# A change to a kernel

A Trainium2 kernel in raw Bass. Each change is traced through the code before it is run; then its result is given, and at the end why.

## The inputs

The reference program's inputs, by name, type and shape:

~~~text
L0_attn_a_x: float32 [1, 2048, 128]
L0_attn_a_W_K: float32 [16, 64, 128]
L0_attn_a_W_Q: float32 [16, 64, 128]
L0_attn_a_W_V: float32 [16, 64, 128]
L0_attn_a_W_O: float32 [128, 1024]
L0_attn_b_w_qkv: float32 [384, 128]
L0_attn_b_b_qkv: float32 [384]
L0_attn_b_w_out: float32 [128, 128]
L0_attn_b_b_out: float32 [128]
L0_ffn_w_red: float32 [128, 16]
L0_ffn_wg: float32 [8, 16]
L0_ffn_w1: float32 [8, 128, 512]
L0_ffn_b1: float32 [8, 512]
L0_ffn_w2: float32 [8, 512, 128]
L0_ffn_b2: float32 [8, 128]
~~~

## The kernel

This version passes the check below. Parts that the changes do not touch are left out, as marked.

~~~python
from contextlib import ExitStack
import concourse.bass as bass
from concourse import mybir
F32 = mybir.dt.float32
F32R = mybir.dt.float32r
BF16 = mybir.dt.bfloat16
I32 = mybir.dt.int32
U32 = mybir.dt.uint32
ALU = mybir.AluOpType
ACT = mybir.ActivationFunctionType
AX = mybir.AxisListType
P = 128
BANK = 512
MASKED = -1e30
LN_EPS = 1e-5
class Shapes:
    def __init__(self, x, w_k, w_g, w_1):
        self.T, self.D = x.shape[1], x.shape[2]
        self.H, self.DH = w_k.shape[0], w_k.shape[1]
        self.NT = self.T // P
        self.NC = self.T // BANK
        self.TPC = BANK // P
        self.PAIRS = self.H * self.DH // P
# ... lines 24 to 30 stand in the diff
    pool.affine_select(out=tile, in_=tile, compare_op=ALU.not_equal, fill=1.0, base=0,
                       pattern=[[-1, P]], channel_multiplier=1).then_inc(ready, 1)
RING = 5
TURNED = 4
def attention_plan(PAIRS, NT, NC, TPC):
    STEPS = NT // 2
    ROWS = 4 * STEPS
    def row(u):
# ... lines 39 to 76 left out
        last = ("act", "exp", p, 4 * j + 3, n - 1)
# ... lines 78 to 113 left out
    for s, (_, after) in steps.items():
        for a in after:
            opens[a].append(s)
    order = {e: [] for e in urgent}
    free_at = {e: 0.0 for e in urgent}
    can_start = {s: 0.0 for s in steps if not needs[s]}
    ended, running, banks, turns, last, now = set(), [], [], [None, None], None, 0.0
# ... lines 121 to 154 left out
def attention(nc, shp, keep, x_in, w_k, w_q, w_v, w_o, fetch):
    T, D, DH, NT, NC, TPC, PAIRS = shp.T, shp.D, shp.DH, shp.NT, shp.NC, shp.TPC, shp.PAIRS
    x, ident = keep["x"], keep["ident"]
    SCALE = float(DH) ** -0.5
    STEPS = NT // 2
    order, row, chunks, width, turned, fixer, run_of = attention_plan(PAIRS, NT, NC, TPC)
# ... lines 161 to 175 left out
    with ExitStack() as ctx:
        def sb(name, shape, dt=F32):
            return ctx.enter_context(nc.sbuf_tensor("at_" + name, shape, dt))
        sems = []
        def sem(name):
            sems.append(nc.alloc_semaphore("at_" + name))
            return sems[-1]
        ps = [ctx.enter_context(nc.psum_tensor(f"at_ps{i}", [P, BANK], F32)) for i in range(8)]
        ring = ps[:RING]
# ... lines 185 to 187 left out
        mv = keep["mv"]
        rstd = sb("rstd", [P, NT])
        xnT = sb("xnT", [D, T])
# ... lines 191 to 199 left out
        xn = prob[1][2][:, 0:NT * D].rearrange("p (t d) -> p t d", d=D)
# ... lines 201 to 210 left out
        s_stat, s_aggr, s_std, s_rstd, s_xn = (sem(n) for n in ("s_stat", "s_aggr", "s_std", "s_rstd", "s_xn"))
# ... lines 212 to 216 left out
        s_scale, s_fix = sem("s_scale"), {e: sem("s_fix_" + e) for e in ("pool", "dve")}
        s_turn = [sem(f"s_turn{h}") for h in range(2)]
        s_probT = [sem(f"s_probT{h}") for h in range(2)]
        s_value, s_zT, s_o, s_add, s_add2 = sem("s_value"), sem("s_zT"), sem("s_o"), sem("s_add"), sem("s_add2")
        N_SET = 4 * PAIRS // TPC + NC
        with nc.Block() as block:
            @block.sync
            def _(sp):
                sp.dma_start(x[:, :, :], x_in[0].rearrange("(t p) d -> p t d", p=P)).then_inc(s_xin, 16)
                for i, (n, w) in enumerate((("q", w_q), ("k", w_k), ("v", w_v))):
                    sp.dma_start(wnat[n], w.rearrange("h f d -> (h f) d").rearrange("(a p) d -> p a d", p=P)).then_inc(s_win[i], 16)
                sp.dma_start(wnat_o, w_o).then_inc(s_win[3], 16)
                for _, p, c in order["sp"]:
                    cols = slice(c * BANK, (c + 1) * BANK)
                    sp.wait_ge(s_lo, count_of["dve", "low", p, c, 1])
# ... lines 232 to 239 stand in the diff
                make_identity(pool, identb[:, :], s_c1, s_const)
                pool.memset(maskb[:, :], 0.0).then_inc(s_c2, 1)
                pool.wait_ge(s_c2, 1)
                pool.affine_select(out=maskb[:, :], in_=maskb[:, :], compare_op=ALU.is_ge, fill=MASKED, base=0,
                                   pattern=[[-1, P]], channel_multiplier=1).then_inc(s_const, 1)
                for it in order["pool"]:
                    kind, p, j = it[:3]
                    n, k, q = chunks(j), j % 2, STEPS * p + j
                    if kind == "gap":
                        pool.wait_ge(s_low, count_of["dve", "peak", p, j])
                        pool.tensor_tensor(gap[:, k, :, 0:n], low[:, k, :].unsqueeze(2).to_broadcast([P, 4, n]), nmax[:, k, :, 0:n],
                                           ALU.subtract).then_inc(s_gap, 1)
# ... lines 252 to 412 left out
            def _(pe):
# ... lines 414 to 440 left out
                for it in order["pe"]:
# ... lines 442 to 498 left out
                    elif kind == "vproject":
                        m = it[2]
                        free_bank(it)
                        for b in range(TPC):
                            t = m * TPC + b
                            last = pe.matmul(ring[use_of[it] % RING][:, b * P:(b + 1) * P], xnT[:, t * P:(t + 1) * P], wT["v"][:, p, :],
# ... lines 505 to 508 left out
def layernorm_steps(keep, shp, stats, mv, rstd, s_stat, s_aggr, s_std, s_rstd):
# ... lines 510 to 519 left out
    def on_scalar(act):
        act.wait_ge(s_aggr, shp.NT)
        act.activation(rstd[:, :], mv[:, :, 1], ACT.Sqrt, bias=keep["eps"][:, 0:1]).then_inc(s_std, 1)
    return on_vector, on_scalar
def skewed(eng, tiles, ring, offsets, emit):
    deepest = max(offsets.values())
    head = -(-(deepest + ring) // ring) * ring
    def peeled(steps):
        for n in steps:
            for stage, off in offsets.items():
                if 0 <= n - off < tiles:
                    emit(stage, 0, n - off)
    peeled(range(head))
    with eng.Fori(head // ring, tiles // ring) as turn:
        for phase in range(ring):
            for stage, off in offsets.items():
                emit(stage, turn, phase - off)
# ... lines 537 to 549 stand in the diff
        sems = []
        def sem(name):
            sems.append(nc.alloc_semaphore(tag + name))
            return sems[-1]
        ps = [ctx.enter_context(nc.psum_tensor(f"{tag}ps{i}", [P, BANK], F32)) for i in range(8)]
        stats, rstd, mv = sb("stats", [P, NT, 6]), sb("rstd", [P, NT]), keep["mv"]
# ... lines 556 to 632 stand in the diff
                def link(ins):
                    links[0] += 1
                    ins.then_inc(s_chain, 1)
                    dve.wait_ge(s_chain, links[0])
                def gate_weights(c):
                    if c == 0:
                        dve.wait_ge(s_wg, 16)
                        link(dve.tensor_tensor(wg2[:, :], wg[:, :], wg[:, :], ALU.mult))
                        dve.tensor_reduce(wgs[:, :], wg2[:, :], AX.X, ALU.add).then_inc(s_wgsq, 1)
                    elif c == 1:
                        dve.wait_ge(s_wgr, 1)
                        link(dve.tensor_scalar(wgr[:, :], wgr[:, :], 1e-4, None, ALU.max))
                        link(dve.reciprocal(wgr[:, :], wgr[:, :]))
                        dve.tensor_scalar(wgn[:, :], wg[:, :], wgr[:, 0:1], None, ALU.mult).then_inc(s_wgn, 1)
                    elif c == 2:
                        dve.wait_ge(s_wgTp, 1)
                        dve.tensor_copy(wredT[:, :], gateT_ps[:, 0:D])
                        dve.tensor_copy(wgnT[:, :], gateT_ps[:, D:D + E]).then_inc(s_wgT, 1)
                    else:
# ... lines 652 to 728 stand in the diff
            def _(act):
                for c in range(NC):
                    if not has_stats:
# ... lines 732 to 804 stand in the diff
    D, NT = shp.D, shp.NT
    HL, DL = shp.HL, D // shp.HL
    VX = HL * (DL + 1)
    OUTER = D * (DL + 1)
    EPS = 1e-6
    U = 2
    x, ident = keep["x"], keep["ident"]
    with ExitStack() as ctx:
        def sb(name, shape, dt=F32):
            return ctx.enter_context(nc.sbuf_tensor("li_" + name, shape, dt))
# ... lines 815 to 817 left out
        def sem(name):
            sems.append(nc.alloc_semaphore("li_" + name))
            return sems[-1]
        sums_ps = ctx.enter_context(nc.psum_tensor("li_sums", [P, 3 * BANK], F32))
        xT_ps, z_ps, qT_ps, st_ps, y_ps = (ctx.enter_context(nc.psum_tensor("li_" + n, [P, BANK], F32))
# ... lines 823 to 825 left out
        stats, mv, rstd = sb("stats", [P, NT, 6]), sb("mv", [P, NT, 2]), sb("rstd", [P, NT])
# ... lines 827 to 833 left out
        xn, xT = pair("xn", [P, D]), pair("xT", [D, P])
        neg, ex = pair("neg", [P, 2 * D]), pair("ex", [P, 2 * D])
# ... lines 836 to 839 left out
        den, o, oT = sb("den", [P, HL]), pair("o", [P, HL, DL]), pair("oT", [P, P])
        s_in, s_bias, s_bout = sem("s_in"), sem("s_bias"), sem("s_bout")
        s_c, s_const, s_init = sem("s_c"), sem("s_const"), sem("s_init")
        s_stat, s_aggr, s_std, s_rstd = sem("s_stat"), sem("s_aggr"), sem("s_std"), sem("s_rstd")
        s_wTp, s_wT, s_dcopy = sem("s_wTp"), sem("s_wT"), sem("s_dcopy")
        s_xn, s_xTp, s_xT, s_z, s_neg, s_ex, s_v, s_qk = (sem(n) for n in ("s_xn", "s_xTp", "s_xT", "s_z", "s_neg", "s_ex", "s_v", "s_qk"))
        s_outer, s_sums, s_prod, s_delta, s_fresh, s_state, s_inter = (
            sem(n) for n in ("s_outer", "s_sums", "s_prod", "s_delta", "s_fresh", "s_state", "s_inter"))
        s_qTp, s_qT, s_own, s_tot, s_den, s_rden, s_o, s_oTp, s_oT, s_out, s_xb, s_x = (
# ... lines 849 to 852 left out
        with nc.Block() as block:
# ... lines 854 to 877 left out
                def emit(stage, turn, c):
                    t, k = U * turn + c, c % U
                    if stage == "bias":
                        pool.wait_ge(s_xn, t + 1)
                        rows = x[:, bass.ds(t, 1), :].rearrange("p a d -> p (a d)")
                        pool.tensor_tensor(rows, rows, bo_all[:, :], ALU.add).then_inc(s_xb, 1)
                    elif stage == "state":
                        pool.wait_ge(s_dcopy, t + 1)
                        pool.tensor_tensor(fresh[k][:, :], mine[k][:, :], block_mask[:, :, :].rearrange("p h e -> p (h e)"), ALU.mult).then_inc(s_fresh, 1)
                        pool.wait_ge(s_fresh, t + 1)
                        if not first(turn, c):
                            pool.wait_ge(s_state, t)
                        pool.tensor_tensor(state[k][:, :], state[1 - k][:, :], fresh[k][:, :], ALU.add).then_inc(s_state, 1)
                    else:
                        pool.wait_ge(s_qk, t + 1)
                        pool.wait_ge(s_v, t + 1)
                        kk = qk[k][:, D:2 * D].rearrange("p (h d) -> p h d", d=DL).unsqueeze(3).to_broadcast([P, HL, DL, DL + 1])
                        vv = v1[k][:, :, :].unsqueeze(2).to_broadcast([P, HL, DL, DL + 1])
                        pool.tensor_tensor(outer[k][:, :, :, :], kk, vv, ALU.mult).then_inc(s_outer, 1)
# ... lines 897 to 940 left out
                def emit(stage, turn, c):
                    t, k = U * turn + c, c % U
                    if stage == "qT":
                        act.wait_ge(s_qTp, t + 1)
                        act.activation(qT[k][:, :], qT_ps[:, 0:P], ACT.Copy).then_inc(s_qT, 1)
                    elif stage == "delta":
                        act.wait_ge(s_delta, t + 1)
                        act.activation(mine[k][:, :], delta, ACT.Copy).then_inc(s_dcopy, 1)
                    elif stage == "xT":
                        act.wait_ge(s_xTp, t + 1)
                        act.activation(xT[k][:, :], xT_ps[:, 0:P], ACT.Copy).then_inc(s_xT, 1)
                    elif stage == "z":
                        act.wait_ge(s_z, t + 1)
                        act.activation(neg[k][:, :], z_ps[:, 0:2 * D], ACT.Relu, scale=-1.0).then_inc(s_neg, 1)
                        act.activation(v1[k][:, :, 0:DL], z_ps[:, 2 * D:3 * D].rearrange("p (h e) -> p h e", e=DL), ACT.Copy).then_inc(s_v, 1)
                        act.wait_ge(s_neg, t + 1)
                        act.activation(ex[k][:, :], neg[k][:, :], ACT.Exp, scale=-1.0).then_inc(s_ex, 1)
                    else:
                        act.wait_ge(s_oTp, t + 1)
                        act.activation(oT[k][:, :], oT_ps, ACT.Copy).then_inc(s_oT, 1)
                skewed(act, NT, U, {"qT": 2, "z": 1, "xT": 0, "delta": 2, "oT": 4}, emit)
            @block.tensor
            def _(pe):
# ... lines 964 to 970 left out
                def emit(stage, turn, c):
# ... lines 972 to 980 left out
                    elif stage == "sums":
# ... lines 982 to 988 left out
                        flat = outer[k][:, :, :, :].rearrange("p h d e -> p (h d e)")
                        for a in range(0, OUTER, BANK):
                            b = min(a + BANK, OUTER)
                            last = pe.matmul(sums_ps[:, a:b], upto[:, :], flat[:, a:b], start=True, stop=True)
# ... lines 993 to 997 left out
                    elif stage == "xT":
# ... lines 999 to 1001 left out
                        pe.transpose(xT_ps[:, 0:P], xn[k][:, :], ident[:, :]).then_inc(s_xTp, 1)
                    elif stage == "z":
# ... lines 1004 to 1007 left out
                        pe.matmul(z_ps[:, 0:3 * D], xT[k][:, :], wT[:, 0:3, :].rearrange("p a f -> p (a f)"), start=True, stop=False)
                        pe.matmul(z_ps[:, 0:3 * D], ones[:, :], b_row[:, :], start=False, stop=True).then_inc(s_z, 1)
                    else:
                        pe.wait_ge(s_o, t + 1)
                        if not first(turn, c):
                            pe.wait_ge(s_x, t)
                        pe.transpose(oT_ps, o[k][:, :, :].rearrange("p h e -> p (h e)"), ident[:, :]).then_inc(s_oTp, 1)
                skewed(pe, NT, U, {"y": 5, "qT": 2, "z": 1, "xT": 0, "sums": 2, "oT": 4}, emit)
# ... lines 1016 to 1025 stand in the diff
            dve.memset(keep["eps"][:, :], LN_EPS)
# ... lines 1027 to 1037 stand in the diff
            pool.iota(keep["prio"][:, :, :], pattern=[[0, NT], [-1, E]], base=E, channel_multiplier=0,
# ... lines 1039 to 1056 stand in the diff
                         f_w2[:, f * P:(f + 1) * P, :].rearrange("e p d -> p e d")).then_inc(keep["s_wall"], 16)
# ... lines 1058 to 1081 stand in the diff
            keep[n] = ctx.enter_context(nc.semaphore(n))
        fetch = prepare(nc, shp, keep, f_w1, f_b1, f_w2, f_b2, scratch_in)
        attention(nc, shp, keep, a_x, w_k, w_q, w_v, w_o, fetch)
        ffn(nc, shp, keep, "f0_", f_wred, f_wg, scratch_in[0], scratch_out[0], True)
        linear_attention(nc, shp, keep, b_wqkv, b_bqkv, b_wout, b_bout)
        ffn(nc, shp, keep, "f1_", f_wred, f_wg, scratch_in[1], scratch_out[1], False, out[0])
_INS = ['L0_attn_a_x', 'L0_attn_a_W_K', 'L0_attn_a_W_Q', 'L0_attn_a_W_V', 'L0_attn_a_W_O',
        'L0_attn_b_w_qkv', 'L0_attn_b_b_qkv', 'L0_attn_b_w_out', 'L0_attn_b_b_out',
        'L0_ffn_w_red', 'L0_ffn_wg', 'L0_ffn_w1', 'L0_ffn_b1', 'L0_ffn_w2', 'L0_ffn_b2']
_OUTS = [((1, 2048, 128), 'float32')]
def kernel(**inputs):
# ... lines 1093 to 1102 left out
    for i, (shape, dtype) in enumerate(_OUTS):
# ... lines 1104 to 1107 left out
    got = tuple(r.results[0][f"out_{i}_dram"] for i in range(len(_OUTS)))
    return got[0]
~~~

## The check

Each version is built for the chip and then run in the instruction-level simulator with its race detector on. The run must end, and the outputs must be finite and agree with the reference within bounds. A version can fail by a data race, a semaphore race, a deadlock, NaN or inf, wrong values, a read of memory that it has not written, or a refusal by the build. The simulator fills memory that was never written with NaN and refuses most reads of bytes that still belong to an earlier tile.

## Change 1, to the kernel above

~~~diff
--- before.py
+++ after.py
@@ -24,7 +24,7 @@
         self.HL = 16
         self.E, self.GD = w_g.shape
         self.FCH = w_1.shape[2] // P
-        self.SLOTS = -(-(self.NT + self.E - 1) // 4) * 4
+        self.SLOTS = self.NT + self.E - 1
 def make_identity(pool, tile, done, ready):
     pool.memset(tile, 0.0).then_inc(done, 1)
     pool.wait_ge(done, 1)
@@ -232,8 +232,8 @@
                     for h in range(2):
                         here, there = slice(DH * h, DH * (h + 1)), slice(DH * (1 - h), DH * (2 - h))
                         sp.dma_start(q_parts[h][there, :, cols].bitcast(F32), q_parts[h][here, :, cols].bitcast(F32)).then_inc(s_second[c], 16)
-                    if p == 0 and c == NC - 1:
-                        fetch(sp)
+                    if c == NC - 1:
+                        fetch(sp, p)
             @block.gpsimd
             def _(pool):
                 make_identity(pool, ident[:, :], s_c0, s_const)
@@ -537,13 +537,14 @@
     peeled(range(tiles, tiles + deepest))
 def static_tile(turn, c):
     return c if isinstance(turn, int) else None
-def ffn(nc, shp, keep, tag, w_red, w_g, scratch_in, scratch_out, has_stats, out=None):
+def ffn(nc, shp, keep, tag, w_red, w_g, scratch_in, scratch_out, has_stats, out=None, beside=None):
     T, D, NT, NC, TPC = shp.T, shp.D, shp.NT, shp.NC, shp.TPC
     E, GD, FCH, SLOTS = shp.E, shp.GD, shp.FCH, shp.SLOTS
-    x, ident, wall = keep["x"], keep["ident"], keep["wall"]
+    x, ident, wall, gate = keep["x"], keep["ident"], keep["wall"], keep["gate"]
     W1, W2, B1, B2 = keep["wall_cols"]
     WCOLS = keep["wall"].shape[2]
-    U = 4
+    U, LOADED = 4, 8
+    make_gate = has_stats
     with ExitStack() as ctx:
         def sb(name, shape, dt=F32):
             return ctx.enter_context(nc.sbuf_tensor(tag + name, shape, dt))
@@ -556,77 +557,87 @@
         xn, xnT = sb("xn", [P, NT, D + 1]), sb("xnT", [D, T])
         wred, wg = sb("wred", [D, GD]), sb("wg", [E, GD])
         wg2, wgs, wgr, wgn, wgnT = sb("wg2", [E, GD]), sb("wgs", [E, 1]), sb("wgr", [E, 1]), sb("wgn", [E, GD]), sb("wgnT", [GD, E])
-        wredT, gate = sb("wredT", [GD, D]), sb("gate", [D, E])
+        wredT = sb("wredT", [GD, D])
         lmax, sub, ex = sb("lmax", [P, NT]), sb("sub", [P, NT, E]), sb("ex", [P, NT, E])
         prio, best = sb("prio", [P, NT, E]), sb("best", [P, NT])
-        onehot = sb("onehot", [P, E, NT], BF16)
+        onehot = sb("onehot", [P, NC, E, TPC], BF16)
         den, score = sb("den", [P, NT]), sb("score", [P, NT])
-        cnt, incl, excl = sb("cnt", [P, E, NT]), sb("incl", [P, E, NT]), sb("excl", [P, E, NT])
-        over, tiles, ends, starts = sb("over", [P, E, NT]), sb("tiles", [P, E]), sb("ends", [P, E]), sb("starts", [P, E])
-        place, pos, pos_u = sb("place", [P, E, NT]), sb("pos", [P, NT]), sb("pos_u", [P, NT], U32)
-        passed, slot_f, slot_e = sb("passed", [1, SLOTS, E]), sb("slot_f", [1, SLOTS]), sb("slot_e", [1, SLOTS], I32)
-        xs = [sb(f"xs{k}", [P, D + 1]) for k in range(U)]
+        over, tiles, ends, gain = sb("over", [P, E, NT]), sb("tiles", [P, E]), sb("ends", [P, E]), sb("gain", [P, E])
+        place, pos, pos_u = sb("place", [P, NC, E, TPC]), sb("pos", [P, NT]), sb("pos_u", [P, NT], U32)
+        passed, moved = sb("passed", [1, SLOTS, E]), sb("moved", [1, SLOTS, E])
+        slot_f, slot_e = sb("slot_f", [1, SLOTS]), sb("slot_e", [1, SLOTS], I32)
+        row_f, slot_row = sb("row_f", [1, SLOTS]), sb("slot_row", [1, SLOTS], I32)
+        xs = [sb(f"xs{k}", [P, D + 1]) for k in range(LOADED)]
         xsT = [sb(f"xsT{k}", [D, P]) for k in range(U)]
         wfix = [sb(f"wfix{k}", [P, WCOLS]) for k in range(U)]
         hT = [sb(f"hT{k}", [P, FCH, P]) for k in range(U)]
         ys = [sb(f"ys{k}", [P, D]) for k in range(U)]
-        token, back = ([sb(f"{n}{k}", [P, 1], U32) for k in range(U)] for n in ("token", "back"))
         got = sb("got", [P, NT, D])
         s_stat, s_aggr, s_std, s_rstd = sem("s_stat"), sem("s_aggr"), sem("s_std"), sem("s_rstd")
         s_gin, s_xn, s_xnTp, s_xnT = sem("s_gin"), sem("s_xn"), sem("s_xnTp"), sem("s_xnT")
         s_wg, s_wgsq, s_wgn, s_wgTp, s_wgT = sem("s_wg"), sem("s_wgsq"), sem("s_wgn"), sem("s_wgTp"), sem("s_wgT")
         s_gateP, s_gate, s_lg, s_sub, s_ex = sem("s_gateP"), sem("s_gate"), sem("s_lg"), sem("s_sub"), sem("s_ex")
         s_hot, s_rank, s_chain, s_pos, s_slot = sem("s_hot"), sem("s_rank"), sem("s_chain"), sem("s_pos"), sem("s_slot")
-        s_ids, s_ready, s_scat, s_wgr, s_sum, s_out = sem("s_ids"), sem("s_ready"), sem("s_scat"), sem("s_wgr"), sem("s_sum"), sem("s_out")
-        s_xs = [sem(f"s_xs{k}") for k in range(U)]
+        s_ids, s_scat, s_wgr, s_sum, s_out = sem("s_ids"), sem("s_scat"), sem("s_wgr"), sem("s_sum"), sem("s_out")
+        s_xs = [sem(f"s_xs{k}") for k in range(LOADED)]
         s_xsTp, s_xsT, s_w, s_h, s_gelu, s_y, s_ys = (sem(n) for n in ("s_xsTp", "s_xsT", "s_w", "s_h", "s_gelu", "s_y", "s_ys"))
-        s_store = [sem(f"s_store{k}") for k in range(U)]
+        s_store = [sem(f"s_store{k}") for k in range(LOADED)]
         s_got = [sem(f"s_got{c}") for c in range(NC)]
-        lg_ps, rank_ps = ps[6], ps[7]
-        lg = lg_ps[:, 0:NT * E].rearrange("p (t e) -> p t e", e=E)
-        gateT_ps, gate_ps = ps[5][0:GD, 0:D + E], ps[4][:, 0:E]
-        rank = rank_ps[:, 0:E * NT].rearrange("p (e t) -> p e t", t=NT)
-        count = rank_ps[:, E * NT:2 * E * NT].rearrange("p (e t) -> p e t", t=NT)
-        def by_tile(ap):
-            return ap.rearrange("p e t -> p t e")
+        gateT_ps, gate_ps = ps[4][0:GD, 0:D + E], ps[5][:, 0:E]
+        def logits(c):
+            return ps[2 + c % 2][:, 0:TPC * E].rearrange("p (t e) -> p t e", e=E)
+        def ranks(c):
+            return ps[6 + c % 2][:, 0:E * (TPC + 1)].rearrange("p (e t) -> p e t", t=TPC + 1)
+        def in_turn(offsets, emit):
+            for n in range(SLOTS + max(offsets.values())):
+                for stage, off in offsets.items():
+                    if 0 <= n - off < SLOTS:
+                        emit(stage, n - off, (n - off) % U)
+        def tiles_of(c):
+            return range(TPC * c, TPC * (c + 1))
         with nc.Block() as block:
             @block.sync
             def _(sp):
-                sp.dma_start(wred[:, :], w_red).then_inc(s_gin, 16)
-                sp.dma_start(wg[:, :], w_g).then_inc(s_wg, 16)
+                if make_gate:
+                    sp.dma_start(wred[:, :], w_red).then_inc(s_gin, 16)
+                    sp.dma_start(wg[:, :], w_g).then_inc(s_wg, 16)
+                if beside:
+                    beside["sync"](sp)
+                sp.wait_ge(s_slot, 2)
                 sp.wait_ge(s_scat, 16 * NT)
-                def emit(stage, turn, c):
-                    s, k = U * turn + c, c % U
-                    if static_tile(turn, c) is None or c >= U:
-                        sp.wait_ge(s_xsT, s - U + 1)
-                    sp.dma_start(xs[k][:, :], scratch_in[bass.ds(s * P, P), :]).then_inc(s_xs[k], 16)
-                skewed(sp, SLOTS, U, {"load": 0}, emit)
-                for k in range(U):
-                    sp.wait_ge(s_store[k], 16 * (SLOTS // U))
-                by_chunk = [ap.rearrange("(c t p) d -> c p t d", p=P, t=TPC) for ap in [scratch_out[0:T, :]] + ([] if out is None else [out])]
+                for s in range(SLOTS):
+                    k = s % LOADED
+                    if s >= LOADED:
+                        sp.wait_ge(s_store[k], 16 * (s // LOADED))
+                    row = sp.value_load(slot_row[0:1, s:s + 1], min_val=0, max_val=E * T + (E - 2) * P)
+                    sp.dma_start(xs[k][:, :], scratch_in[bass.ds(row, P), :]).then_inc(s_xs[k], 16)
+                for k in range(LOADED):
+                    sp.wait_ge(s_store[k], 16 * len(range(k, SLOTS, LOADED)))
+                rows = scratch_out[1:T + 1, :].rearrange("(c t p) d -> c p t d", p=P, t=TPC)
                 for c in range(NC):
-                    sp.dma_start(got[:, c * TPC:(c + 1) * TPC, :], by_chunk[0][c]).then_inc(s_got[c], 16)
+                    sp.dma_start(got[:, TPC * c:TPC * (c + 1), :], rows[c]).then_inc(s_got[c], 16)
                 if out is not None:
+                    rows = out.rearrange("(c t p) d -> c p t d", p=P, t=TPC)
                     for c in range(NC):
                         sp.wait_ge(s_sum, c + 1)
-                        sp.dma_start(by_chunk[1][c], x[:, c * TPC:(c + 1) * TPC, :]).then_inc(s_out, 16)
+                        sp.dma_start(rows[c], x[:, TPC * c:TPC * (c + 1), :]).then_inc(s_out, 16)
                     sp.wait_ge(s_out, 16 * NC)
             @block.gpsimd
             def _(pool):
-                pool.iota(xn[:, :, D:D + 1].bitcast(U32), pattern=[[P, NT], [0, 1]], base=0, channel_multiplier=1).then_inc(s_ids, 1)
+                pool.iota(xn[:, :, D:D + 1].bitcast(U32), pattern=[[P, NT], [0, 1]], base=1, channel_multiplier=1).then_inc(s_ids, 1)
+                if beside:
+                    beside["gpsimd"](pool)
                 pool.wait_ge(s_ids, 1)
-                pool.wait_ge(keep["s_scratch"], 64)
-                pool.wait_ge(s_pos, 1)
+                pool.wait_ge(keep["s_scratch"], keep["scratch_ready"])
                 for t in range(NT):
+                    pool.wait_ge(s_pos, t // TPC + 1)
                     pool.indirect_dma_start(scratch_in[:, :], bass.IndirectOffsetOnAxis(ap=pos_u[:, t:t + 1], axis=0),
                                             xn[:, t, :], None).then_inc(s_scat, 16)
-                def emit(stage, turn, c):
-                    s, k = U * turn + c, c % U
+                for s in range(SLOTS):
+                    k = s % LOADED
                     pool.wait_ge(s_ys, s + 1)
-                    pool.sem_inc(s_ready, 1)
-                    pool.indirect_dma_start(scratch_out[:, :], bass.IndirectOffsetOnAxis(ap=back[k][:, :], axis=0),
-                                            ys[k][:, :], None).then_inc(s_store[k], 16)
-                skewed(pool, SLOTS, U, {"store": 0}, emit)
+                    pool.indirect_dma_start(scratch_out[:, :], bass.IndirectOffsetOnAxis(ap=xs[k][:, D:D + 1].bitcast(U32), axis=0),
+                                            ys[s % U][:, :], None).then_inc(s_store[k], 16)
             @block.vector
             def _(dve):
                 links = [0]
@@ -652,77 +663,96 @@
                         dve.wait_ge(s_gateP, 1)
                         dve.tensor_copy(gate[:, :], gate_ps).then_inc(s_gate, 1)
                 def statistics(c):
-                    rows = range(c * TPC, (c + 1) * TPC)
-                    for t in rows:
+                    for t in tiles_of(c):
                         dve.bn_stats(stats[:, t, :], x[:, t, :]).then_inc(s_stat, 1)
-                    for t in rows:
+                    for t in tiles_of(c):
                         dve.wait_ge(s_stat, t + 1)
                         dve.bn_aggr(mv[:, t, :], stats[:, t, :]).then_inc(s_aggr, 1)
-                if not has_stats:
-                    statistics(0)
-                for c in range(NC):
-                    if not has_stats and c + 1 < NC:
-                        statistics(c + 1)
-                    rows = slice(c * TPC, (c + 1) * TPC)
+                def norm(c):
+                    rows = slice(TPC * c, TPC * (c + 1))
                     dve.wait_ge(s_std, c + 1)
                     dve.reciprocal(rstd[:, rows], rstd[:, rows]).then_inc(s_rstd, 1)
                     dve.wait_ge(s_rstd, c + 1)
-                    for t in range(c * TPC, (c + 1) * TPC):
+                    for t in tiles_of(c):
                         dve.tensor_scalar(xn[:, t, 0:D], x[:, t, :], mv[:, t, 0:1], rstd[:, t:t + 1],
                                           ALU.subtract, ALU.mult).then_inc(s_xn, 1)
-                    gate_weights(c)
-                dve.wait_ge(s_lg, 1)
-                link(dve.tensor_reduce(lmax[:, :], lg, AX.X, ALU.max))
-                dve.tensor_tensor(sub[:, :, :], lg, lmax[:, :].unsqueeze(2).to_broadcast([P, NT, E]), ALU.subtract).then_inc(s_sub, 1)
-                dve.wait_ge(s_sub, 1)
-                link(dve.scalar_tensor_tensor(prio[:, :, :], sub[:, :, :], 0.0, keep["prio"][:, :, :], ALU.is_ge, ALU.mult))
-                link(dve.tensor_reduce(best[:, :], prio[:, :, :], AX.X, ALU.max))
-                dve.tensor_tensor(by_tile(onehot[:, :, :]), prio[:, :, :], best[:, :].unsqueeze(2).to_broadcast([P, NT, E]),
-                                  ALU.is_equal).then_inc(s_hot, 1)
-                dve.wait_ge(s_ex, 1)
-                link(dve.tensor_reduce(den[:, :], ex[:, :, :], AX.X, ALU.add))
-                link(dve.reciprocal(score[:, :], den[:, :]))
-                dve.wait_ge(s_rank, 1)
-                link(dve.tensor_copy(cnt[:, :, :], count))
-                flat = [a[:, :, :].rearrange("p e t -> p (e t)") for a in (incl, keep["restart"], cnt)]
-                link(dve.tensor_tensor_scan(flat[0], flat[1], flat[2], 0.0, ALU.mult, ALU.add))
-                dve.tensor_tensor(excl[:, :, :], incl[:, :, :], cnt[:, :, :], ALU.subtract)
-                link(dve.tensor_tensor(over[:, :, :], incl[:, :, NT - 1:NT].to_broadcast([P, E, NT]), keep["full"][:, :, :], ALU.is_gt))
+                def choose(c):
+                    rows = slice(TPC * c, TPC * (c + 1))
+                    dve.wait_ge(s_lg, c + 1)
+                    link(dve.tensor_reduce(lmax[:, rows], logits(c), AX.X, ALU.max))
+                    dve.tensor_tensor(sub[:, rows, :], logits(c), lmax[:, rows].unsqueeze(2).to_broadcast([P, TPC, E]),
+                                      ALU.subtract).then_inc(s_sub, 1)
+                    dve.wait_ge(s_sub, c + 1)
+                    link(dve.scalar_tensor_tensor(prio[:, rows, :], sub[:, rows, :], 0.0, keep["prio"][:, rows, :], ALU.is_ge, ALU.mult))
+                    link(dve.tensor_reduce(best[:, rows], prio[:, rows, :], AX.X, ALU.max))
+                    dve.tensor_tensor(onehot[:, c, :, :].rearrange("p e t -> p t e"), prio[:, rows, :],
+                                      best[:, rows].unsqueeze(2).to_broadcast([P, TPC, E]), ALU.is_equal).then_inc(s_hot, 1)
+                def find_place(c):
+                    dve.wait_ge(s_rank, c + 1)
+                    link(dve.tensor_tensor(place[:, c, :, :], ranks(c)[:, :, 0:TPC], onehot[:, c, :, :], ALU.mult))
+                    rows = slice(TPC * c, TPC * (c + 1))
+                    link(dve.tensor_reduce(pos[:, rows], place[:, c, :, :].rearrange("p e t -> p t e"), AX.X, ALU.add))
+                    dve.tensor_copy(pos_u[:, rows], pos[:, rows]).then_inc(s_pos, 1)
+                if not has_stats:
+                    statistics(0)
+                    statistics(1)
+                for c in range(NC):
+                    norm(c)
+                    if make_gate:
+                        gate_weights(c)
+                    else:
+                        if c >= 1:
+                            choose(c - 1)
+                        if c + 2 < NC:
+                            statistics(c + 2)
+                        if c >= 1:
+                            find_place(c - 1)
+                if make_gate:
+                    choose(0)
+                    for c in range(1, NC):
+                        choose(c)
+                        find_place(c - 1)
+                else:
+                    choose(NC - 1)
+                find_place(NC - 1)
+                count = ranks(NC - 1)[:, :, TPC:TPC + 1]
+                link(dve.tensor_tensor(over[:, :, :], count.to_broadcast([P, E, NT]), keep["full"][:, :, :], ALU.is_gt))
                 link(dve.tensor_reduce(tiles[:, :], over[:, :, :], AX.X, ALU.add))
                 link(dve.tensor_tensor_scan(ends[:, :], keep["ones8"][:, :], tiles[:, :], 0.0, ALU.mult, ALU.add))
-                link(dve.tensor_tensor(starts[:, :], ends[:, :], tiles[:, :], ALU.subtract))
-                link(dve.scalar_tensor_tensor(place[:, :, :], starts[:, :].unsqueeze(2).to_broadcast([P, E, NT]), float(P), excl[:, :, :],
-                                              ALU.mult, ALU.add))
-                link(dve.tensor_tensor(place[:, :, :], rank, place[:, :, :], ALU.add))
-                link(dve.tensor_tensor(place[:, :, :], place[:, :, :], onehot[:, :, :], ALU.mult))
-                link(dve.tensor_reduce(pos[:, :], by_tile(place[:, :, :]), AX.X, ALU.add))
-                dve.tensor_copy(pos_u[:, :], pos[:, :]).then_inc(s_pos, 1)
+                dve.tensor_scalar(gain[:, :], tiles[:, :], -float(P), float(T), ALU.mult, ALU.add)
                 link(dve.tensor_tensor(passed[:, :, :], keep["slots"][:, :, :], ends[0:1, :].unsqueeze(1).to_broadcast([1, SLOTS, E]), ALU.is_ge))
+                link(dve.tensor_tensor(moved[:, :, :], passed[:, :, :], gain[0:1, :].unsqueeze(1).to_broadcast([1, SLOTS, E]), ALU.mult))
+                link(dve.tensor_reduce(row_f[:, :], moved[:, :, :], AX.X, ALU.add))
+                dve.scalar_tensor_tensor(slot_row[:, :], keep["slots"][:, :, 0], float(P), row_f[:, :], ALU.mult, ALU.add).then_inc(s_slot, 1)
                 link(dve.tensor_reduce(slot_f[:, :], passed[:, :, :], AX.X, ALU.add))
                 dve.tensor_scalar(slot_e[:, :], slot_f[:, :], float(E - 1), None, ALU.min).then_inc(s_slot, 1)
+                dve.wait_ge(s_ex, NC)
+                link(dve.tensor_reduce(den[:, :], ex[:, :, :], AX.X, ALU.add))
+                dve.reciprocal(score[:, :], den[:, :])
+                if beside:
+                    beside["vector"](dve)
                 dve.wait_ge(keep["s_wall"], 16 * (2 * FCH + 2))
-                dve.wait_ge(s_slot, 1)
-                def emit(stage, turn, c):
-                    s, k = U * turn + c, c % U
+                dve.wait_ge(s_slot, 2)
+                def emit(stage, s, k):
                     if stage == "weights":
-                        if static_tile(turn, c) is None or c >= U:
+                        if s >= U:
                             dve.wait_ge(s_ys, s - U + 1)
-                        e = dve.value_load(slot_e[0:1, bass.ds(s, 1)], min_val=0, max_val=E - 1)
+                        e = dve.value_load(slot_e[0:1, s:s + 1], min_val=0, max_val=E - 1)
                         dve.tensor_copy(wfix[k][:, :], wall[:, bass.ds(e, 1), :].rearrange("p a n -> p (a n)")).then_inc(s_w, 1)
                     elif stage == "xT":
                         dve.wait_ge(s_xsTp, s + 1)
-                        dve.tensor_copy(token[k][:, :], xs[k][:, D:D + 1].bitcast(U32))
-                        dve.tensor_copy(xsT[k][:, :], ps[c % 2][:, 0:P]).then_inc(s_xsT, 1)
+                        if s >= U:
+                            dve.wait_ge(s_h, s - U + 1)
+                        dve.tensor_copy(xsT[k][:, :], ps[s % 2][:, 0:P]).then_inc(s_xsT, 1)
                     else:
                         dve.wait_ge(s_y, s + 1)
-                        if static_tile(turn, c) is None or c >= U:
-                            dve.wait_ge(s_store[k], 16 * (turn + c // U))
-                        dve.tensor_copy(back[k][:, :], token[k][:, :])
-                        dve.tensor_tensor(ys[k][:, :], ps[4 + c % 2][:, 0:D], wfix[k][:, B2], ALU.add).then_inc(s_ys, 1)
-                skewed(dve, SLOTS, U, {"xT": 1, "weights": 0, "y": 3}, emit)
+                        if s >= U:
+                            dve.wait_ge(s_store[(s - U) % LOADED], 16 * ((s - U) // LOADED + 1))
+                        dve.tensor_tensor(ys[k][:, :], ps[4 + s % 2][:, 0:D], wfix[k][:, B2], ALU.add).then_inc(s_ys, 1)
+                in_turn({"xT": 1, "weights": 0, "y": 3}, emit)
                 for c in range(NC):
                     dve.wait_ge(s_got[c], 16)
-                    for t in range(c * TPC, (c + 1) * TPC):
+                    for t in tiles_of(c):
                         last = dve.scalar_tensor_tensor(x[:, t, :], got[:, t, :], score[:, t:t + 1], x[:, t, :], ALU.mult, ALU.add)
                     last.then_inc(s_sum, 1)
             @block.scalar
@@ -732,73 +762,110 @@
                         act.wait_ge(s_aggr, (c + 1) * TPC)
                     rows = slice(c * TPC, (c + 1) * TPC)
                     act.activation(rstd[:, rows], mv[:, rows, 1], ACT.Sqrt, bias=keep["eps"][:, 0:1]).then_inc(s_std, 1)
-                    if c == 1:
+                    if make_gate and c == 1:
                         act.wait_ge(s_wgsq, 1)
                         act.activation(wgr[:, :], wgs[:, :], ACT.Sqrt).then_inc(s_wgr, 1)
+                    if not make_gate and c:
+                        act.wait_ge(s_xnTp, c)
+                        act.activation(xnT[:, (c - 1) * BANK:c * BANK], ps[(c - 1) % 2][:, :], ACT.Copy).then_inc(s_xnT, 1)
+                for c in range(0 if make_gate else NC - 1, NC):
+                    act.wait_ge(s_xnTp, c + 1)
+                    act.activation(xnT[:, c * BANK:(c + 1) * BANK], ps[c % 2][:, :], ACT.Copy).then_inc(s_xnT, 1)
                 for c in range(NC):
-                    act.wait_ge(s_xnTp, c + 1)
-                    act.activation(xnT[:, c * BANK:(c + 1) * BANK], ps[c][:, :], ACT.Copy).then_inc(s_xnT, 1)
-                act.wait_ge(s_sub, 1)
-                act.activation(ex[:, :, :], sub[:, :, :], ACT.Exp).then_inc(s_ex, 1)
-                def emit(stage, turn, c):
-                    s, k = U * turn + c, c % U
+                    act.wait_ge(s_sub, c + 1)
+                    act.activation(ex[:, TPC * c:TPC * (c + 1), :], sub[:, TPC * c:TPC * (c + 1), :], ACT.Exp).then_inc(s_ex, 1)
+                if beside:
+                    beside["scalar"](act, ps[4])
+                def emit(stage, s, k):
                     act.wait_ge(s_w, s + 1)
                     act.wait_ge(s_h, s + 1)
+                    if s >= U:
+                        act.wait_ge(s_y, s - U + 1)
                     for f in range(FCH):
-                        last = act.activation(hT[k][:, f, :], ps[2 + c % 2][:, f * P:(f + 1) * P], ACT.Gelu,
+                        last = act.activation(hT[k][:, f, :], ps[2 + s % 2][:, f * P:(f + 1) * P], ACT.Gelu,
                                               bias=wfix[k][:, B1.start + f:B1.start + f + 1])
                     last.then_inc(s_gelu, 1)
-                skewed(act, SLOTS, U, {"gelu": 2}, emit)
+                in_turn({"gelu": 2}, emit)
             @block.tensor
             def _(pe):
-                for t in range(NT):
-                    pe.wait_ge(s_xn, t + 1)
-                    last = pe.transpose(ps[t // TPC][:, t % TPC * P:(t % TPC + 1) * P], xn[:, t, 0:D], ident[:, :])
-                    if t % TPC == TPC - 1:
-                        last.then_inc(s_xnTp, 1)
-                    if t == 2 * TPC - 1:
-                        pe.wait_ge(s_gin, 16)
-                        pe.transpose(gateT_ps[:, 0:D], wred[:, :], ident[:, :])
-                        pe.wait_ge(s_wgn, 1)
-                        pe.transpose(gateT_ps[:, D:D + E], wgn[:, :], ident[0:E, 0:E]).then_inc(s_wgTp, 1)
-                    elif t == 3 * TPC - 1:
-                        pe.wait_ge(s_wgT, 1)
-                        pe.matmul(gate_ps, wredT[:, :], wgnT[:, :], start=True, stop=True).then_inc(s_gateP, 1)
-                pe.wait_ge(s_gate, 1)
-                for t in range(NT):
-                    pe.wait_ge(s_xnT, t // TPC + 1)
-                    last = pe.matmul(lg[:, t, :], xnT[:, t * P:(t + 1) * P], gate[:, :], start=True, stop=True)
-                last.then_inc(s_lg, 1)
-                pe.wait_ge(s_hot, 1)
-                hot = onehot[:, :, :].rearrange("p e t -> p (e t)")
-                pe.matmul(rank_ps[:, 0:E * NT], keep["before"][:, :], hot, start=True, stop=True)
-                pe.matmul(rank_ps[:, E * NT:2 * E * NT], keep["all"][:, :], hot, start=True, stop=True).then_inc(s_rank, 1)
-                def emit(stage, turn, c):
-                    s, k = U * turn + c, c % U
-                    first = static_tile(turn, c) is not None and c < 2
+                def turn(c):
+                    if c >= 2:
+                        pe.wait_ge(s_xnT, c - 1)
+                    for t in tiles_of(c):
+                        pe.wait_ge(s_xn, t + 1)
+                        last = pe.transpose(ps[c % 2][:, t % TPC * P:(t % TPC + 1) * P], xn[:, t, 0:D], ident[:, :])
+                    last.then_inc(s_xnTp, 1)
+                def score_experts(c):
+                    pe.wait_ge(s_xnT, c + 1)
+                    if c >= 2:
+                        pe.wait_ge(s_sub, c - 1)
+                    for t in tiles_of(c):
+                        last = pe.matmul(logits(c)[:, t % TPC, :], xnT[:, t * P:(t + 1) * P], gate[:, :], start=True, stop=True)
+                    last.then_inc(s_lg, 1)
+                def rank(c):
+                    pe.wait_ge(s_hot, c + 1)
+                    if c >= 2:
+                        pe.wait_ge(s_pos, c - 1)
+                    pe.matmul(ranks(c), keep["all"][0:1, :], keep["region"][:, :, :], start=True, stop=False)
+                    for d in range(c):
+                        for t in range(TPC):
+                            pe.matmul(ranks(c), keep["all"][:, :], onehot[:, d, :, t:t + 1].to_broadcast([P, E, TPC + 1]), start=False, stop=False)
+                    for t in range(TPC):
+                        pe.matmul(ranks(c)[:, :, t:t + 1], keep["before"][:, :], onehot[:, c, :, t:t + 1], start=False, stop=False)
+                        last = pe.matmul(ranks(c)[:, :, t + 1:TPC + 1], keep["all"][:, :], onehot[:, c, :, t:t + 1].to_broadcast([P, E, TPC - t]),
+                                         start=False, stop=t == TPC - 1)
+                    last.then_inc(s_rank, 1)
+                turn(0)
+                if make_gate:
+                    pe.wait_ge(s_gin, 16)
+                    pe.transpose(gateT_ps[:, 0:D], wred[:, :], ident[:, :])
+                    pe.wait_ge(s_wgn, 1)
+                    pe.transpose(gateT_ps[:, D:D + E], wgn[:, :], ident[0:E, 0:E]).then_inc(s_wgTp, 1)
+                    turn(1)
+                    pe.wait_ge(s_wgT, 1)
+                    pe.matmul(gate_ps, wredT[:, :], wgnT[:, :], start=True, stop=True).then_inc(s_gateP, 1)
+                    turn(2)
+                    turn(3)
+                    pe.wait_ge(s_gate, 1)
+                    for c in range(NC):
+                        score_experts(c)
+                        if c:
+                            rank(c - 1)
+                else:
+                    for c in range(1, NC):
+                        turn(c)
+                        score_experts(c - 1)
+                        if c >= 2:
+                            rank(c - 2)
+                    score_experts(NC - 1)
+                    rank(NC - 2)
+                rank(NC - 1)
+                if beside:
+                    pe.wait_ge(beside["tensor"](pe, ps[4]), 1)
+                def emit(stage, s, k):
                     if stage == "xT":
-                        pe.wait_ge(s_xs[k], 16 * (turn + c // U + 1))
-                        if not first:
+                        pe.wait_ge(s_xs[s % LOADED], 16 * (s // LOADED + 1))
+                        if s >= 2:
                             pe.wait_ge(s_xsT, s - 1)
-                        pe.transpose(ps[c % 2][:, 0:P], xs[k][:, 0:D], ident[:, :]).then_inc(s_xsTp, 1)
+                        pe.transpose(ps[s % 2][:, 0:P], xs[s % LOADED][:, 0:D], ident[:, :]).then_inc(s_xsTp, 1)
                     elif stage == "h":
                         pe.wait_ge(s_xsT, s + 1)
                         pe.wait_ge(s_w, s + 1)
-                        if not first:
+                        if s >= 2:
                             pe.wait_ge(s_gelu, s - 1)
                         for f in range(FCH):
-                            last = pe.matmul(ps[2 + c % 2][:, f * P:(f + 1) * P], wfix[k][:, f * P:(f + 1) * P], xsT[k][:, :],
+                            last = pe.matmul(ps[2 + s % 2][:, f * P:(f + 1) * P], wfix[k][:, f * P:(f + 1) * P], xsT[k][:, :],
                                              start=True, stop=True)
                         last.then_inc(s_h, 1)
                     else:
                         pe.wait_ge(s_gelu, s + 1)
-                        if not first:
+                        if s >= 2:
                             pe.wait_ge(s_ys, s - 1)
                         for f in range(FCH):
-                            last = pe.matmul(ps[4 + c % 2][:, 0:D], hT[k][:, f, :], wfix[k][:, W2.start + f * D:W2.start + (f + 1) * D],
+                            last = pe.matmul(ps[4 + s % 2][:, 0:D], hT[k][:, f, :], wfix[k][:, W2.start + f * D:W2.start + (f + 1) * D],
                                              start=f == 0, stop=f == FCH - 1)
                         last.then_inc(s_y, 1)
-                skewed(pe, SLOTS, U, {"xT": 1, "h": 2, "y": 3}, emit)
+                in_turn({"xT": 1, "h": 2, "y": 3}, emit)
         nc.clear_and_free_semaphores(sems)
         nc.all_engine_barrier()
 def linear_attention(nc, shp, keep, w_qkv, b_qkv, w_out, b_out):
@@ -1016,10 +1083,11 @@
         nc.clear_and_free_semaphores(sems)
         nc.all_engine_barrier()
 def prepare(nc, shp, keep, f_w1, f_b1, f_w2, f_b2, scratch_ins):
-    E, FCH, D, NT, SLOTS = shp.E, shp.FCH, shp.D, shp.NT, shp.SLOTS
+    E, FCH, D, NT, SLOTS, TPC = shp.E, shp.FCH, shp.D, shp.NT, shp.SLOTS, shp.TPC
     W1, W2, B1, B2 = keep["wall_cols"]
     wall = keep["wall"]
     s_z, s_c = keep["s_z"], keep["s_c"]
+    PIECES = shp.PAIRS - 2
     with nc.Block() as block:
         @block.vector
         def _(dve):
@@ -1027,11 +1095,11 @@
             dve.memset(keep["zeros"][:, :], 0.0).then_inc(s_z, 1)
             dve.memset(keep["ones8"][:, :], 1.0)
             dve.memset(keep["all"][:, :], 1.0)
-            dve.wait_ge(s_c, 1)
-            dve.tensor_scalar(keep["restart"][:, :, :], keep["restart"][:, :, :], 1.0, None, ALU.min)
+            dve.wait_ge(s_c, 2)
+            dve.tensor_copy(keep["region"][:, :, :], keep["region_f"][:, :, :])
         @block.gpsimd
         def _(pool):
-            pool.iota(keep["restart"][:, :, :], pattern=[[0, E], [1, NT]], base=0, channel_multiplier=0,
+            pool.iota(keep["region_f"][:, :, :], pattern=[[shp.T, E], [0, TPC + 1]], base=0, channel_multiplier=0,
                       allow_small_or_imprecise_dtypes=True).then_inc(s_c, 1)
             pool.iota(keep["full"][:, :, :], pattern=[[0, E], [P, NT]], base=0, channel_multiplier=0,
                       allow_small_or_imprecise_dtypes=True)
@@ -1039,18 +1107,22 @@
                       allow_small_or_imprecise_dtypes=True)
             pool.iota(keep["slots"][:, :, :], pattern=[[1, SLOTS], [0, E]], base=0, channel_multiplier=0,
                       allow_small_or_imprecise_dtypes=True)
-            pool.iota(keep["unused"][:, :], pattern=[[P, SLOTS]], base=shp.T, channel_multiplier=1).then_inc(s_z, 1)
+            pool.wait_ge(s_c, 1)
+            pool.memset(keep["region_f"][:, :, TPC:TPC + 1], 0.0).then_inc(s_c, 1)
             pool.memset(keep["before"][:, :], 1.0).then_inc(s_c, 1)
-            pool.wait_ge(s_c, 2)
+            pool.wait_ge(s_c, 3)
             pool.affine_select(out=keep["before"][:, :], in_=keep["before"][:, :], compare_op=ALU.is_gt, fill=0.0, base=0,
                                pattern=[[1, P]], channel_multiplier=-1)
-    def fetch(sp):
-        sp.wait_ge(s_z, 2)
-        for scratch in scratch_ins:
-            rows = scratch.rearrange("(s p) d -> p s d", p=P)
-            sp.dma_start(rows[:, :, 0:D], keep["zeros"][:, :].unsqueeze(1).to_broadcast([P, SLOTS, D])).then_inc(keep["s_scratch"], 16)
-            sp.dma_start(rows[:, :, D:D + 1], keep["unused"][:, :].bitcast(F32).unsqueeze(2),
-                         allow_slow_non_contiguous=True).then_inc(keep["s_scratch"], 16)
+    def fetch(sp, p):
+        if 1 <= p <= PIECES:
+            sp.wait_ge(s_z, 1)
+            for scratch in scratch_ins:
+                rows = scratch.rearrange("(s p) d -> p s d", p=P)
+                n = rows.shape[1]
+                a, b = n * (p - 1) // PIECES, n * p // PIECES
+                sp.dma_start(rows[:, a:b, :], keep["zeros"][:, :].unsqueeze(1).to_broadcast([P, b - a, D + 1])).then_inc(keep["s_scratch"], 16)
+        if p:
+            return
         sp.dma_start(wall[:, :, W1], f_w1.rearrange("e d f -> d e f")).then_inc(keep["s_wall"], 16)
         for f in range(FCH):
             sp.dma_start(wall[:, :, W2.start + f * D:W2.start + (f + 1) * D],
@@ -1058,24 +1130,25 @@
             sp.dma_start(wall[:, :, B1.start + f:B1.start + f + 1],
                          f_b1[:, f * P:(f + 1) * P].rearrange("e (p a) -> p e a", a=1), allow_slow_non_contiguous=True).then_inc(keep["s_wall"], 16)
         sp.dma_start(wall[:, :, B2], f_b2.unsqueeze(0).to_broadcast([P, E, D])).then_inc(keep["s_wall"], 16)
+    keep["scratch_ready"] = 16 * 2 * PIECES
     return fetch
 def bass_hybrid_layers(nc, a_x, w_k, w_q, w_v, w_o, b_wqkv, b_bqkv, b_wout, b_bout,
                        f_wred, f_wg, f_w1, f_b1, f_w2, f_b2, out):
     shp = Shapes(a_x, w_k, f_wg, f_w1)
     NT, D, E = shp.NT, shp.D, shp.E
     hid = shp.FCH * P
-    scratch_in = [nc.dram_tensor(f"slots_in{i}", (shp.SLOTS * P, D + 1), F32).ap() for i in range(2)]
-    scratch_out = [nc.dram_tensor(f"slots_out{i}", (shp.T + shp.SLOTS * P, D), F32).ap() for i in range(2)]
+    scratch_in = [nc.dram_tensor(f"slots_in{i}", (shp.E * shp.T + (shp.E - 1) * P, D + 1), F32).ap() for i in range(2)]
+    scratch_out = [nc.dram_tensor(f"slots_out{i}", (shp.T + 1, D), F32).ap() for i in range(2)]
     with ExitStack() as ctx:
         def sb(name, shape, dt=F32):
             return ctx.enter_context(nc.sbuf_tensor(name, shape, dt))
         keep = {
-            "x": sb("x", [P, NT, D]), "ident": sb("ident", [P, P]), "eps": sb("eps", [P, 1]), "zeros": sb("zeros", [P, D]),
+            "x": sb("x", [P, NT, D]), "ident": sb("ident", [P, P]), "eps": sb("eps", [P, 1]), "zeros": sb("zeros", [P, D + 1]), "gate": sb("gate", [D, E]),
             "wall": sb("wall", [P, E, 2 * hid + shp.FCH + D]),
             "wall_cols": (slice(0, hid), slice(hid, 2 * hid), slice(2 * hid, 2 * hid + shp.FCH),
                           slice(2 * hid + shp.FCH, 2 * hid + shp.FCH + D)),
-            "restart": sb("restart", [P, E, NT]), "full": sb("full", [P, E, NT]), "prio": sb("prio", [P, NT, E]),
-            "slots": sb("slots", [1, shp.SLOTS, E]), "unused": sb("unused", [P, shp.SLOTS], U32), "mv": sb("mv", [P, NT, 2]), "ones8": sb("ones8", [P, E]),
+            "region": sb("region", [1, E, shp.TPC + 1], BF16), "region_f": sb("region_f", [1, E, shp.TPC + 1]), "full": sb("full", [P, E, NT]), "prio": sb("prio", [P, NT, E]),
+            "slots": sb("slots", [1, shp.SLOTS, E]), "mv": sb("mv", [P, NT, 2]), "ones8": sb("ones8", [P, E]),
             "before": sb("before", [P, P], BF16), "all": sb("all", [P, P], BF16),
         }
         for n in ("s_z", "s_c", "s_scratch", "s_wall"):
~~~

### Trace

1. Hunks in order.
- `SLOTS` becomes `NT + E - 1`.
- `fetch(sp, p)` is called for every p at the last chunk.
- `ffn`: `gate` moves into `keep`; `LOADED = 8` `xs` buffers and `s_store`; tables become chunked (`onehot`, `place`); `moved`, `gain`, `row_f`, `slot_row` are new; `token`, `back`, `cnt`, `incl`, `excl`, `starts` go.
- Banks: logits in ps[2], ps[3]; ranks in ps[6], ps[7]; gate work in ps[4], ps[5]; `xn` transposes in ps[0], ps[1].
- Sync loads by `slot_row`; gpsimd stores through the index column of `xs`.
- Vector: `norm`, `choose`, `find_place` per chunk. Scalar and tensor are reordered to match.
- `prepare`: `region`, `region_f`, zero fill in pieces; `scratch_in` and `scratch_out` are resized.

2. Slots. T = 2048 gives NT = 16, NC = 4, TPC = 4. The names `ones8` and `[P, E]` suggest E = 8, so SLOTS = 23. Does the last load stay inside `scratch_in`? A dead slot has passed all experts, so its row is 128·s + 8·2048 − 128·total. With total at least 16 and s = 22, that is 16384 + 768, equal to `E * T + (E - 2) * P`. Adding 128 rows reaches `E*T + (E-1)*P`, the tensor's size. The access fits.

3. Row formula for a live slot: `moved` sums T − 128·tiles over passed experts, so row = 2048·e + 128·(s − starts). `region` supplies 2048·e to the rank, at most 14336 = 7·2048, exact in bf16. `region_f` is written by iota, its last column is zeroed after `s_c` 1, and the copy waits `s_c` 2. Places and loads agree.

4. `gain` is unlinked; does `moved` read it early? The linked `passed` stands between them, and the vector engine must finish that before `moved`. The Trainium skill's VectorE page says one intervening DVE instruction removes the stale read. Closed.

5. Rank sums. The first matmul has `start=True` over all 40 columns; later ones have `start=False`. Column t gets region, earlier chunks, earlier tiles through `all`, and its own tile through `before`. Column 4 gets the count. The PSUM page's rule for written bits is met because the first write covers every column.

6. `xs` reuse: slot 8 reloads buffer 0 after `s_store[0]` reaches 16, and that store follows `s_ys`, hence also the transpose. `ys[s % 4]` waits the store of s − 4 under its own `s_store` entry. Both close.

7. Unused rows now carry token 0, so padding from several stores writes row 0 of `scratch_out`. Stores have no wait on one another. Is that a problem? Row 0 is outside `scratch_out[1:T+1, :]`, so its value is never read. Whether the detector counts two indirect writes of row 0 is not shown; the Trainium skill's DMA page does want unique indices within one scatter. A possible race remains.

8. First call (`make_gate` true). Vector: norm(0) and gate weights 0, norm(1), and so on. Gate weights 1 waits `s_wgr`; scalar does that at c = 1 after `s_wgsq`. Gate weights 2 waits `s_wgTp`, issued by tensor after turn(0), which needs `s_wgn` from step 1. Gate weights 3 waits `s_gateP`, issued after turn(1). turn(2) waits `s_xnT` 1, which scalar gives after its sqrt loop. Then vector runs choose(0), choose(1), find_place(0); tensor runs score 0, score 1, rank(0). rank(0) needs `s_hot` 1 from choose(0). The order is satisfiable, as is the ending choose(3), find_place(2), find_place(3) against score 3, rank(2), rank(3).

9. Second call (`has_stats` False, so `make_gate` False). Vector order: statistics(0), statistics(1); c = 0: norm(0), statistics(2); c = 1: norm(1), choose(0), statistics(3), find_place(0); c = 2: norm(2), choose(1), find_place(1); then c = 3.
Tensor order: turn(0); c = 1: turn(1), score_experts(0), no rank because `if c >= 2:`; c = 2: turn(2), score_experts(1), rank(0).

10. Does each wait get its increment?
- norm(0) has `s_std` 1; turn(0) raises `s_xnTp` to 1.
- Scalar at c = 1 does the sqrt (`s_std` 2), waits `s_xnTp` 1, copies, and `s_xnT` is 1.
- norm(1) runs; turn(1) raises `s_xnTp` to 2.
- score_experts(0) waits `s_xnT` 1 and sets `s_lg` 1. choose(0) sets `s_hot` 1. statistics(3) runs.
- find_place(0) then executes `dve.wait_ge(s_rank, c + 1)`, needing `s_rank` 1.

11. Who gives `s_rank` 1? Only rank(0), by `last.then_inc(s_rank, 1)`. On tensor it follows turn(2). turn(2) passes `pe.wait_ge(s_xnT, c - 1)` at 1, then for t = 8 does `pe.wait_ge(s_xn, t + 1)`, needing 9. After norm(0) and norm(1) `s_xn` is 8; the ninth increment is in norm(2), behind find_place(0) in the vector program.

12. Could the vector or tensor engine go round its wait? Each instruction stream meets its `wait_ge` in program order. The PSUM page gives VectorE a strict FIFO, and TensorE only pulls weight loads forward, with matmuls in program order. Vector waits for rank(0), tensor waits for norm(2). Scalar's sqrt for c = 2 does not raise either semaphore. The cycle closes on every schedule.

13. Weighing. The padding writes of row 0 are a possible race, met in the first call but resting on unseen detector behaviour. The cycle in steps 9 to 12 is certain whatever the data and timing. The forecast is that the second `ffn` stops for ever with vector at find_place(0) on `s_rank` 1 and tensor at turn(2) on `s_xn` 9.

Verdict before the run: it deadlocks (chance of passing: 3 in 100).

### Result

The version failed with a data race.

~~~text
RaceCondition: Single-core race (core 0)
WRITE(slots_out0) without proper synchronization with prior op WRITE(slots_out0) that updates f0_s_store3 to 16, but this WRITE only waited on f0_s_store3 >= 0. Both are SDMA packets (numbered per (queue, engine) ring, over the whole run, in the order their producers registered them): prior is packets on SWDGE queue 0 (qPoolDynamic) engines 0,1,2,3,4,5,6,7,8,9,10,11,12,13,14,15 (#19 on engine 0); current is packets on SWDGE queue 0 (qPoolDynamic) engines 11,12,13,14,15 (#21 on engine 0): the two DMAs spray these bytes over their engines differently (or the simulator does not know which engine  [cut]
Prior Instruction I-16803 :  PL DMACopy out=[dt.float32@slots_out0_set:[[128, 2049], [1, 128]]] in=[dt.float32@f0_ys3_set:[[128, 128], [1, 128]], dt.uint32@f0_xs3_set+128:[[129, 128], [1, 1]], R[Pool_last_index_16801]] queue=qPoolDynamic mode=Copy oob_is_err=True cce_op=AluOpType.bypass single_packet=False ant_dge_precooked=False  update:S[f0_s_store3]+=16
Current Instruction I-16811 :  PL DMACopy out=[dt.float32@slots_out0_set:[[128, 2049], [1, 128]]] in=[dt.float32@f0_ys1_set:[[128, 128], [1, 128]], dt.uint32@f0_xs5_set+128:[[129, 128], [1, 1]], R[Pool_last_index_16809]] queue=qPoolDynamic mode=Copy oob_is_err=True cce_op=AluOpType.bypass single_packet=False ant_dge_precooked=False  update:S[f0_s_store5]+=16
~~~

## Trying a fix

Step 7 found it: the prior store, slot 3 (`f0_xs3`, `f0_s_store3`), and the current one, slot 5 (`f0_xs5`), both scatter padding to row 0 of `slots_out0`, unordered. Each store must await its predecessor. The cycle of steps 9 to 12 also stands; `rank(c - 1)` must precede `turn(c + 1)`.

~~~diff
--- before.py
+++ after.py
@@ -637,4 +637,6 @@
                     k = s % LOADED
                     pool.wait_ge(s_ys, s + 1)
+                    if s:
+                        pool.wait_ge(s_store[(s - 1) % LOADED], 16 * ((s - 1) // LOADED + 1))
                     pool.indirect_dma_start(scratch_out[:, :], bass.IndirectOffsetOnAxis(ap=xs[k][:, D:D + 1].bitcast(U32), axis=0),
                                             ys[s % U][:, :], None).then_inc(s_store[k], 16)
@@ -836,8 +838,6 @@
                         turn(c)
                         score_experts(c - 1)
-                        if c >= 2:
-                            rank(c - 2)
+                        rank(c - 1)
                     score_experts(NC - 1)
-                    rank(NC - 2)
                 rank(NC - 1)
                 if beside:
~~~

Each store now issues after the whole previous store has landed, so row 0 has ordered writers between DMAs. Repeated zeros inside one store remain; the row is never read, but the detector might object to them. In the second `ffn`, choose(0) feeds rank(0) before turn(2) waits for norm(2), and chunks 1 to 3 follow alike. The added waits need only earlier stores. No space is added. Later code that has not yet run is the main remaining risk. Chance of passing: 80 in 100.

The patched version passed the check.

The run confirms that the two hunks together pass; neither was tested alone, and the patched version was not run on a chip. The patch cures the race between stores but adds more order than needed: stores without padding lose their overlap too. Padding rows inside one store still share row 0, where no wait can order them; the check did not report them, and row 0 is never read. "Each store must await its predecessor" is too strong: distinct destinations for the padding rows would also do. Likewise for "must precede `turn(c + 1)`": moving `find_place` behind the next `norm` is another place to mend.

## Why change 1 failed

The deciding rule comes from the Trainium skill's DMA page: nothing orders DMAs across the 16 engines. Before the change the ids of `keep["unused"]` gave each padding row its own destination. The message does not print the row that the two stores share; that it is row 0 follows from the code, since every token row has its own index. The pair was not run on a chip; by the code it cannot change the output: the failing version reads `scratch_out[1:T + 1, :]`, so row 0 is never used.

For the second fault the rule is program order: an engine cannot reach an increment behind a wait that it has not passed.

The trace in hindsight. Step 7 found the place, then left it as possible because "whether the detector counts two indirect writes of row 0 is not shown". With E = 8, as the name `ones8` suggests, 23 slots of 128 rows hold 2048 tokens, so 896 rows are always padding, over at least 7 stores. By step 6 the `ys` of a slot waits for the store four slots before, so its sentence that stores have no wait on one another is too broad; but at most 6 of 23 stores can lie four or more apart. Two unordered writes of one row were therefore certain. That row 0 is unread does not remove a write-write race.

Step 13 ranked it below the deadlock, though it noted that the race is met in the first `ffn` call while the cycle is in the second. The cycle of steps 9 to 12 holds in the code; the race stopped the check before it could show. The patched version lacks it: `rank(c - 1)` precedes the next `turn`, so `find_place(c - 1)` no longer depends on a later `norm`.

To carry over. When a change gives padding rows of an indirect store a shared dummy index, check which semaphore orders each store against every other store that may hold that index, not only the next; an unread destination row is still a race for this checker. Among certain faults that each stop the simulator's run, rank first the one met in the earlier call.
